# A change to a kernel

A Trainium2 kernel in Tile. Each change is traced through the code before it is run; then its result is given, and at the end why.

## The reference

~~~python
import numpy as np
import jax
import jax.numpy as jnp
def _softmax(x, axis=-1):
    return jax.nn.softmax(x, axis=axis)
def _gelu(x):
    return jax.nn.gelu(x, approximate=True)
def _silu(x):
    return jax.nn.silu(x)
def _sigmoid(x):
    return jax.nn.sigmoid(x)
def _layernorm(x, axis=-1, eps=1e-05):
    m = jnp.mean(x, axis=axis, keepdims=True)
    v = jnp.var(x, axis=axis, keepdims=True)
    return (x - m) / jnp.sqrt(v + eps)
def _scatter_add(tgt, idx, src, axis=0):
    return tgt.at[idx].add(src)
def _segment_sum(src, seg, n):
    return jax.ops.segment_sum(src, seg, n)
kernel_name = 'mk_macaron_d1_jaxref_r8_2f255a'
def setup_inputs(seed: int=0):
    np.random.seed(seed)
    _w = jnp.asarray
    def _L0_attn_setup():
        import jax, jax.numpy as jnp
        import numpy as np
        D_INNER = 256
        D_STATE = 16
        key = jax.random.key(seed)
        k1, k2 = jax.random.split(key)
        B, L = (4, 256)
        x = jax.random.normal(k1, (B, L, D_INNER), dtype=jnp.float32)
        A_init = jnp.arange(1, D_STATE + 1, dtype=jnp.float32)
        A_log = jnp.log(jnp.broadcast_to(A_init[None, :], (D_INNER, D_STATE)))
        D = jnp.ones((D_INNER,), dtype=jnp.float32)
        fan_in = D_INNER
        bound = 1.0 / np.sqrt(fan_in)
        W_xproj = jax.random.uniform(k2, (D_INNER + 2 * D_STATE, D_INNER), minval=-bound, maxval=bound, dtype=jnp.float32)
        return {'x': x, 'A_log': A_log, 'D': D, 'W_xproj': W_xproj}
    _L0_attn_in = _L0_attn_setup()
    def _L0_ffn_setup():
        import jax, jax.numpy as jnp
        import numpy as np
        E, TOPK, H, I, NSH = (8, 2, 256, 640, 2)
        B, S = (2, 128)
        key = jax.random.key(seed)
        ks = jax.random.split(key, 8)
        sc = 0.02
        return {'x': jax.random.normal(ks[0], (B, S, H), dtype=jnp.float32), 'w_router': jax.random.normal(ks[1], (E, H), dtype=jnp.float32), 'wg': jax.random.normal(ks[2], (E, I, H), dtype=jnp.float32) * sc, 'wu': jax.random.normal(ks[3], (E, I, H), dtype=jnp.float32) * sc, 'wd': jax.random.normal(ks[4], (E, H, I), dtype=jnp.float32) * sc, 'sg': jax.random.normal(ks[5], (NSH, I, H), dtype=jnp.float32) * sc, 'su': jax.random.normal(ks[6], (NSH, I, H), dtype=jnp.float32) * sc, 'sd': jax.random.normal(ks[7], (NSH, H, I), dtype=jnp.float32) * sc}
    _L0_ffn_in = _L0_ffn_setup()
    _d = {'L0_attn_x': _L0_attn_in['x'], 'L0_attn_A_log': _L0_attn_in['A_log'], 'L0_attn_D': _L0_attn_in['D'], 'L0_attn_W_xproj': _L0_attn_in['W_xproj'], 'L0_ffn_w_router': _L0_ffn_in['w_router'], 'L0_ffn_wg': _L0_ffn_in['wg'], 'L0_ffn_wu': _L0_ffn_in['wu'], 'L0_ffn_wd': _L0_ffn_in['wd'], 'L0_ffn_sg': _L0_ffn_in['sg'], 'L0_ffn_su': _L0_ffn_in['su'], 'L0_ffn_sd': _L0_ffn_in['sd']}
    _x0 = _d['L0_attn_x']
    _d['L0_attn_x'] = jax.random.normal(jax.random.fold_in(jax.random.key(seed), 1), (4, 256, 256), dtype=_x0.dtype)
    del _x0
    return _d
def reference(L0_attn_x, L0_attn_A_log, L0_attn_D, L0_attn_W_xproj, L0_ffn_w_router, L0_ffn_wg, L0_ffn_wu, L0_ffn_wd, L0_ffn_sg, L0_ffn_su, L0_ffn_sd):
    def _L0_attn_ref(x, A_log, D, W_xproj):
        import jax, jax.numpy as jnp
        import numpy as np
        D_INNER = 256
        D_STATE = 16
        Bsz, L, Dm = x.shape
        N = A_log.shape[1]
        x_proj = jnp.einsum('bld,ed->ble', x, W_xproj)
        dt = jax.nn.softplus(x_proj[..., :Dm])
        B_ssm = x_proj[..., Dm:Dm + N]
        C_ssm = x_proj[..., Dm + N:]
        A = -jnp.exp(A_log)
        def step(h, inp):
            x_t, dt_t, B_t, C_t = inp
            A_bar = jnp.exp(dt_t[..., None] * A)
            B_bar = dt_t[..., None] * B_t[:, None, :]
            h = A_bar * h + B_bar * x_t[..., None]
            y_t = jnp.einsum('bdn,bn->bd', h, C_t) + D * x_t
            return (h, y_t)
        xs = (jnp.swapaxes(x, 0, 1), jnp.swapaxes(dt, 0, 1), jnp.swapaxes(B_ssm, 0, 1), jnp.swapaxes(C_ssm, 0, 1))
        h0 = jnp.zeros((Bsz, Dm, N), dtype=x.dtype)
        _, ys = jax.lax.scan(step, h0, xs)
        return jnp.swapaxes(ys, 0, 1)
    def _L0_ffn_ref(x, w_router, wg, wu, wd, sg, su, sd):
        import jax, jax.numpy as jnp
        import numpy as np
        E, TOPK, H, I, NSH = (8, 2, 256, 640, 2)
        B, S = (2, 128)
        b, s, h = x.shape
        xt = x.reshape(-1, h)
        T = xt.shape[0]
        logits = jnp.einsum('th,eh->te', xt.astype(jnp.float32), w_router.astype(jnp.float32))
        scores = jax.nn.sigmoid(logits)
        topk_w, topk_i = jax.lax.top_k(scores, TOPK)
        topk_w = topk_w / jnp.sum(topk_w, axis=-1, keepdims=True)
        comb = jnp.zeros((T, E), dtype=xt.dtype)
        comb = comb.at[jnp.arange(T)[:, None], topk_i].add(topk_w.astype(xt.dtype))
        gate = jax.nn.silu(jnp.einsum('th,eih->tei', xt, wg))
        up = jnp.einsum('th,eih->tei', xt, wu)
        expert_out = jnp.einsum('tei,ehi->teh', gate * up, wd)
        out = jnp.einsum('te,teh->th', comb, expert_out)
        sgate = jax.nn.silu(jnp.einsum('th,jih->tji', xt, sg))
        sup = jnp.einsum('th,jih->tji', xt, su)
        out = out + jnp.einsum('tji,jhi->th', sgate * sup, sd)
        return out.reshape(b, s, h)
    x = L0_attn_x
    x = x + 0.5 * _L0_ffn_ref(_layernorm(x, axis=-1), L0_ffn_w_router, L0_ffn_wg, L0_ffn_wu, L0_ffn_wd, L0_ffn_sg, L0_ffn_su, L0_ffn_sd)
    x = x + _L0_attn_ref(_layernorm(x, axis=-1), L0_attn_A_log, L0_attn_D, L0_attn_W_xproj)
    x = x + 0.5 * _L0_ffn_ref(_layernorm(x, axis=-1), L0_ffn_w_router, L0_ffn_wg, L0_ffn_wu, L0_ffn_wd, L0_ffn_sg, L0_ffn_su, L0_ffn_sd)
    return x
_drawn_inputs = setup_inputs
def setup_inputs(seed=0):
    import zlib
    import numpy as np
    out = dict(_drawn_inputs(seed))
    spreads = {'L0_attn_D': (1.0, 0.2)}
    factors = {'L0_ffn_w_router': 4.585, 'L0_ffn_wg': 3.966, 'L0_ffn_wu': 3.882, 'L0_ffn_wd': 3.939}
    for name, (base, spread) in spreads.items():
        noise = np.random.default_rng([zlib.crc32(name.encode()), seed]).standard_normal(out[name].shape)
        drawn = base * np.exp(spread * noise) if base else spread * noise
        out[name] = jnp.asarray(drawn.astype(out[name].dtype))
    for name, factor in factors.items():
        out[name] = (out[name] * factor).astype(out[name].dtype)
    return out
~~~

## The kernel

This version passes the check below. Parts that the changes do not touch are left out, as marked.

~~~python
from contextlib import ExitStack, contextmanager
import concourse.bass as bass
import concourse.tile as tile
from concourse import mybir
from concourse.masks import make_identity
from concourse._compat import with_exitstack
F32 = mybir.dt.float32
F16 = mybir.dt.float16
I32 = mybir.dt.int32
AF = mybir.ActivationFunctionType
ALU = mybir.AluOpType
AX = mybir.AxisListType
PSUM = bass.MemoryType.PSUM
DRAM = bass.MemoryType.DRAM
P = 128
T = 1024
H = 256
E = 8
NSH = 2
I = 640
NI = I // P
G2 = 2 * I
NB = 4
NT = T // P
NS = 16
NMORE = (2 * T) // P - 1
NBLK = E + NMORE
ROW = 2 * H
SX = 2.0 ** 11
SW = 2.0 ** 8
SH = 2.0 ** 4
SGU = 1.0 / (SX * SW)
SHU = SH * SGU
SY = 0.5 / (SH * SW)
LMIN = -87.25
DPRE = 5
PLO = ()
LNACT = ()
BIG = 1.5 * P * 2.0 ** 23
S1N = 3
FIRST = (11, 4)
WIN = (40, 17, 17)
AHEAD = 4
FRONT = 2
LAG = 2
HTB = 4
RGU = 4
YB = 2
MIX = (10,10)
DS = 3, (3, 4)
DW = 1, (2, 2)
SB = (2, 3, 1, 1)
HB = 3
BB = 3
NAB = 2
NUSUAL = 12
ALIAS = {"kv": "r_gt", "hotb": "r_eq", "bs": "r_pr", "mp": "r_gt", "nbk": "r_gt"}
CHUNKS = ((0, 256), (512, 256), (1024, 128))
PASSES = ((0, 0), (0, 1), (1, 0))
def _drain(g):
    for _ in g:
        pass
def _interleave(*gens):
    live = [[g, n, 0] for g, n in gens]
    while live:
        best = min(live, key=lambda s: s[2] / s[1])
        try:
            next(best[0])
            best[2] += 1
        except StopIteration:
            live.remove(best)
@with_exitstack
def kernel_body(ctx: ExitStack, tc: tile.TileContext, x, wgu, wd, wr, wx, alog, dvec, out):
    nc = tc.nc
    pool = lambda name, bufs, **kw: ctx.enter_context(tc.tile_pool(name=name, bufs=bufs, **kw))
# ... lines 76 to 78 left out
    sm = pool("small", 2)
    dp = pool("dram", 1, space=DRAM)
    w_s = wp.tile([P, NSH, 3, 2, G2], F16, name="w_s")
    w_r = wp.tile([P, E, 3, 2, G2], F16, name="w_r")
    xa = cp.tile([P, NT, H], F32, name="xa")
    x_t = x.rearrange("b (t p) h -> p (b t) h", p=P)
    out_r = out.rearrange("b l h -> (b l) h")
    def region(i):
        return w_s[:, i] if i < NSH else w_r[:, i - NSH]
    LAST = NSH + E - 1
    def load_expert(i, last):
        e = E + i if i < NSH else i - NSH
        srcs = wgu[e, :, 0], wgu[e, :, 1], wd[e].rearrange("p c h -> p (c h)")
        view = lambda j, n: region(j)[:, n].rearrange("p a c -> p (a c)").bitcast(F32)
        raws = [view(i + 1, n) for n in range(3)] if i < LAST else [view(i, 1), view(i, 2), last]
        for n in range(3) if i < LAST else (2, 0, 1):
            nc.sync.dma_start(raws[n], srcs[n])
            yield
        raws_of[i] = raws
    raws_of = {}
    def split_expert(i):
        for n, raw in enumerate(raws_of[i]):
            hi, lo = region(i)[:, n, 0], region(i)[:, n, 1]
            if (i, n) in PLO:
                nc.scalar.activation(raw, raw, AF.Copy, scale=SW)
# ... lines 104 to 112 left out
    wr_sb = cp.tile([P, 2, E], F32, name="wr_sb")
# ... lines 114 to 117 left out
    a_neg = cp.tile([P, 2, NS], F32, name="a_neg")
    nc.sync.dma_start(a_neg, alog)
    id32 = cp.tile([P, P], F32, name="id32")
    make_identity(nc, id32)
    id16 = cp.tile([P, P], F16, name="id16")
    nc.vector.tensor_copy(id16, id32)
    mhalf = cp.tile([P, 2], F32, name="mhalf")
    nc.vector.memset(mhalf, -0.5)
    ones16 = cp.tile([P, P], F16, name="ones16")
    nc.vector.memset(ones16, 1.0)
    tri16 = cp.tile([P, P], F16, name="tri16")
# ... lines 129 to 131 left out
    low = cp.tile([P, E, E], F16, name="low")
# ... lines 133 to 135 left out
    def iota(shape, pattern, base, mult, name):
        t = cp.tile(shape, F32, name=name)
        nc.gpsimd.iota(t, pattern, base=base, channel_multiplier=mult, allow_small_or_imprecise_dtypes=True)
        return t
# ... lines 140 to 143 left out
    row = cp.tile([P, P], F16, name="row")
    nc.gpsimd.iota(row, [[-1, P]], base=0, channel_multiplier=0, allow_small_or_imprecise_dtypes=True)
    chain = cp.tile([P, E * NT], F16, name="chain")
    nc.vector.memset(chain, 1.0)
    nc.vector.memset(chain.rearrange("p (e t) -> p e t", t=NT)[:, :, 0:1], 0.0)
    ones8 = cp.tile([P, E], F32, name="ones8")
    nc.vector.memset(ones8, 1.0)
    vals = cp.tile([P, 2, NT, E], F32, name="vals")
    xs = [dp.tile([T, ROW], F16, name=f"xs{f}") for f in range(2)]
    acc = [dp.tile([T + P, H], F32, name=f"acc{f}") for f in range(2)]
    bc_d = [dp.tile([2 * NS, 256], F32, name=f"bc_d{b}") for b in range(NB)]
    def layernorm(b, tg, scale=1.0):
        xn = sm.tile([P, 2, H], F32, tag="xn", name=f"xn_{tg}{b}", bufs=1)
        st = sm.tile([P, 2, 6], F32, tag="lnst", name=f"lnst_{tg}{b}")
        mv = sm.tile([P, 2, 2], F32, tag="lnmv", name=f"lnmv_{tg}{b}")
        rs = sm.tile([P, 2], F32, tag="lnrs", name=f"lnrs_{tg}{b}")
# ... lines 160 to 164 left out
        if tg in LNACT:
            nb = sm.tile([P, 2], F32, tag="lnnb", name=f"lnnb_{tg}{b}")
# ... lines 167 to 175 left out
    def transpose32(bank, xn, tg, b):
        pt = bank(f"pt32_{tg}{b}")
        for k in range(2):
            for i in range(2):
                nc.tensor.transpose(pt[:, k * 256 + i * P:k * 256 + (i + 1) * P],
                                    xn[:, i, k * P:(k + 1) * P], id32)
        xnT = sm.tile([P, 2, 256], F32, tag="xnT", name=f"xnT_{tg}{b}")
        nc.scalar.activation(xnT.rearrange("p k l -> p (k l)"), pt, AF.Copy)
        return xnT
    def split_tokens(rows, xn):
        for i in range(2):
            nc.scalar.activation(rows[:, i, 0:H], xn[:, i], AF.Copy)
            nc.gpsimd.tensor_tensor(rows[:, i, H:2 * H], xn[:, i], rows[:, i, 0:H], ALU.subtract)
    def shared_xT(bank, rows, tg, b):
        pt = bank(f"pt16_{tg}{b}", F16, 1024)
        for hl in range(2):
            for k in range(2):
                for i in range(2):
                    o = (hl * 2 + k) * 256 + i * P
                    c = hl * H + k * P
                    nc.tensor.transpose(pt[:, o:o + P], rows[:, i, c:c + P], id16)
        xT = xtp.tile([P, 2, 2, 256], F16, tag="xT", name=f"xT_{tg}{b}")
        nc.scalar.activation(xT.rearrange("p a k l -> p (a k l)"), pt, AF.Copy)
        return xT
    def logits(lg, o, xnT):
        for i in range(2):
            for k in range(2):
                nc.tensor.matmul(lg[:, o + i * E:o + (i + 1) * E], xnT[:, k, i * P:(i + 1) * P], wr_sb[:, k],
                                 start=k == 0, stop=k == 1)
    def routing(rp, f):
        new = lambda shape, s, dt: rp.tile(shape, dt, tag=f"q_{s}", name=f"{s}{f}", bufs=1)
        q = {"cum": new([P, NT, E] if f else [P, E * NT], "cum", F16), "sel": new([P, 2, NT, E], "sel", F16),
             "kk": new([P, 2, NT], "kk", F32), "val": new([P, 2, NT, 3], "val", F16),
             "nrf": new([P, 2, NT], "nrf", F16), "first": new([P, 2, NT], "first", F16)}
        if f:
            nc.vector.memset(q["cum"][:, NT - 1], 0.0)
            q["last"] = q["cum"][:, NT - 1]
        else:
            q["last"] = q["cum"].rearrange("p (e t) -> p e t", t=NT)[:, :, NT - 1]
            q["head"] = q["cum"].rearrange("p (e t) -> p e t", t=NT)[:, :, 1]
        nc.vector.tensor_copy(q["val"][:, :, :, 0], tok1)
        return q
    def route(rp, bank, lg, q, f, t0, nt):
        nm = lambda s: f"{s}_{f}_{t0}"
        tmp = lambda shape, s, dt=F32: rp.tile(shape, dt, tag=f"r_{s}", name=nm(s), bufs=1)
        N = nt * E
# ... lines 222 to 225 left out
        nc.scalar.activation(ex, ex, AF.Exp, scale=-1.0 / SX)
# ... lines 227 to 289 left out
    def finalize(rp, bank, q, f):
        nm = lambda s: f"{s}_{f}"
        new = lambda shape, s, dt=F32: sm.tile(shape, dt, tag=f"z_{s}", name=nm(s), bufs=1)
        tmp = lambda shape, s, dt=F32: rp.tile(shape, dt, tag=ALIAS.get(s, f"z_{s}"), name=nm(s), bufs=1)
# ... lines 294 to 296 left out
            nc.tensor.matmul(cnt[:, E:2 * E], ones16, q["head"], start=True, stop=True)
        hots = []
        for a in range(2):
            hot = rp.tile([P, NT, P], F16, tag="hh", name=nm(f"hot{a}"), bufs=HB)
# ... lines 301 to 311 left out
        nb = tmp([P, E], "nb")
        nc.vector.tensor_reduce(nb, nbk, AX.X, ALU.add)
        end = tmp([P, E], "end")
        nc.vector.tensor_tensor_scan(end, ones8, nb, 0.0, ALU.mult, ALU.add)
        nc.vector.tensor_tensor(nb, end, nb, ALU.subtract)
        bs = tmp([P, 2 * NT, E], "bs")
        nc.vector.tensor_tensor(bs, q["sel"].rearrange("p a t e -> p (a t) e"),
                                nb[:, None].to_broadcast([P, 2 * NT, E]), ALU.mult)
        bk = tmp([P, 2 * NT], "bk")
        nc.vector.tensor_reduce(bk, bs, AX.X, ALU.add)
        nc.vector.scalar_tensor_tensor(bk, bk, float(P), q["kk"].rearrange("p a t -> p (a t)"), ALU.mult, ALU.add)
        full = [P, 2 * NT, NMORE]
        nc.vector.tensor_tensor(hot[:, :, E:], bk.unsqueeze(2).to_broadcast(full),
                                jblk[:, None].to_broadcast(full), ALU.is_equal)
        full = [P, 2 * NT, 3, NBLK]
        kv = tmp(full, "kv", F16)
        nc.vector.tensor_tensor(kv, hot[:, :, None].to_broadcast(full),
                                q["val"].rearrange("p a t c -> p (a t) c").unsqueeze(3).to_broadcast(full),
                                ALU.mult)
        pm = bank(nm("pm"))
        for i in range(2 * NT):
            nc.tensor.matmul(pm[:, :3 * NBLK], hots[i // NT][:, i % NT],
                             kv[:, i].rearrange("p c j -> p (c j)"), start=i == 0, stop=i == 2 * NT - 1)
        le = tmp([1, NMORE, E], "le")
        full = [1, NMORE, E]
        nc.vector.scalar_tensor_tensor(le, end[0:1, None, :].to_broadcast(full), float(P),
                                       jblk[0:1, :, None].to_broadcast(full), ALU.mult, ALU.is_lt)
        bef = tmp([1, NMORE], "bef")
        nc.vector.tensor_reduce(bef, le, AX.X, ALU.add)
        be = new([1, NMORE], "be", I32)
        nc.vector.tensor_scalar(be, bef, float(E - 1), None, ALU.min)
        mp = tmp([P, 3, NBLK], "mp")
        nc.vector.tensor_copy(mp.rearrange("p c j -> p (c j)"), pm[:, :3 * NBLK])
        src = new([P, NBLK], "src", I32)
        nc.vector.tensor_scalar(src, mp[:, 0], -1.0, 0.0, ALU.add, ALU.max)
        wt = new([P, NBLK], "wt")
        nc.vector.tensor_tensor(wt, mp[:, 1], mp[:, 2], ALU.add)
        nc.vector.tensor_scalar(wt, wt, SY / SX, None, ALU.mult)
        pad = tmp([P, NBLK], "pad")
        nc.vector.tensor_scalar(pad, mp[:, 0], 0.5, dump, ALU.is_lt, ALU.mult)
        dst = new([P, NBLK], "dst", I32)
        nc.vector.tensor_tensor(dst, pad, src, ALU.add)
        used = new([1, 1], "used", I32)
        if f == 0:
            over = tmp([1, 1], "over")
            nc.vector.tensor_reduce(over, cnt[0:1, E:2 * E], AX.X, ALU.max)
            nc.vector.tensor_scalar(over, over, P + 0.5, float(2 * NBLK), ALU.is_gt, ALU.mult)
            nc.vector.tensor_tensor(used, over, end[0:1, E - 1:E], ALU.add)
        else:
            nc.vector.tensor_copy(used, end[0:1, E - 1:E])
        return be, src, dst, wt, used
    def expert(e):
        return e if isinstance(e, int) else bass.ds(e, 1)
    def block_load(rp, bank, plan, f, j):
        xb = rp.tile([P, ROW], F16, tag="xb", name=f"xb_{f}{j}", bufs=4)
        nc.gpsimd.indirect_dma_start(xb, None, xs[f][:, :], bass.IndirectOffsetOnAxis(plan[1][:, j:j + 1], 0))
        return xb
    def block_front(rp, plan, f, j, xb):
        xbT = rp.tile([P, 4, P], F16, tag="xbT", name=f"xbT_{f}{j}", bufs=3)
        nc.sync.dma_start_transpose(xbT, xb)
        return xbT
    def block_up(rp, bank, f, j, ev, xbT, hs, c):
        c0, w = CHUNKS[c]
        gu = bank("gu", f"gu_{f}{j}{c}")
        n = 0
        for k in range(2):
            for xi, wi in PASSES:
                nc.tensor.matmul(gu[:, :2 * w], xbT[:, xi * 2 + k],
                                 w_r[:, expert(ev), k, wi, c0:c0 + 2 * w],
                                 start=n == 0, stop=n == 5)
                n += 1
        sg = rp.tile([P, 256], F32, tag="sg", name=f"sg_{f}{j}{c}")
        nc.scalar.activation(sg[:, :w], gu[:, :w], AF.Silu, scale=SGU)
        nc.vector.scalar_tensor_tensor(sg[:, :w], gu[:, w:2 * w], SHU, sg[:, :w], ALU.mult, ALU.mult)
        hi, lo = (hs[:, q * I + c0 // 2:q * I + c0 // 2 + w] for q in range(2))
        nc.scalar.activation(hi, sg[:, :w], AF.Copy)
        nc.vector.tensor_tensor(lo, sg[:, :w], hi, ALU.subtract)
    def block_turn(rp, f, j, hs):
        hT = rp.tile([P, 2 * NI, P], F16, tag="hT", name=f"hT_{f}{j}", bufs=HTB)
        nc.sync.dma_start_transpose(hT, hs)
        return hT
    def block_down(rp, bank, plan, f, j, ev, hT):
        py = bank("y", f"py_{f}{j}")
        for c in range(NI):
            nc.tensor.matmul(py, hT[:, c], w_r[:, expert(ev), 2, :, c * H:(c + 1) * H],
                             start=c == 0, stop=False)
            nc.tensor.matmul(py[:, :H], hT[:, NI + c], w_r[:, expert(ev), 2, 0, c * H:(c + 1) * H],
                             start=False, stop=c == NI - 1)
        yo = rp.tile([P, H], F32, tag="yo", name=f"yo_{f}{j}")
        nc.scalar.activation(yo, py[:, :H], AF.Copy, scale=plan[3][:, j:j + 1])
        nc.vector.scalar_tensor_tensor(yo, py[:, H:], plan[3][:, j:j + 1], yo, ALU.mult, ALU.add)
        nc.gpsimd.indirect_dma_start(acc[f][:, :], bass.IndirectOffsetOnAxis(plan[2][:, j:j + 1], 0), yo, None,
                                     compute_op=ALU.add)
    def preload(plan, f):
        x2 = sm.tile([P, FRONT, ROW], F16, tag="xn", name=f"xb_{f}", bufs=1)
        t2 = sm.tile([P, FRONT, 4, P], F16, tag="xnT", name=f"xbT_{f}")
        for j in range(FRONT):
            nc.gpsimd.indirect_dma_start(x2[:, j], None, xs[f][:, :],
                                         bass.IndirectOffsetOnAxis(plan[1][:, j:j + 1], 0))
            nc.sync.dma_start_transpose(t2[:, j], x2[:, j])
        return {j: t2[:, j] for j in range(FRONT)}
    def run_blocks(rp, bank, plan, f, j0, j1, pre):
        xb = {j: block_load(rp, bank, plan, f, j) for j in range(j0 + len(pre), min(j0 + AHEAD, j1))}
        xbT = dict(pre) or {j: block_front(rp, plan, f, j, xb.pop(j)) for j in range(j0, min(j0 + FRONT, j1))}
        ev, hT = {}, {}
        for j in range(j0, j1 + LAG):
            if j < j1:
                ev[j] = j
                if j >= E:
                    ev[j] = nc.tensor.value_load(plan[0][0:1, j - E:j - E + 1], min_val=0, max_val=E - 1)
                hs = rp.tile([P, 2 * I], F16, tag="hs", name=f"hs_{f}{j}")
                for c in range(3):
                    block_up(rp, bank, f, j, ev[j], xbT[j], hs, c)
                hT[j] = block_turn(rp, f, j, hs)
            if j + FRONT < j1:
                xbT[j + FRONT] = block_front(rp, plan, f, j + FRONT, xb.pop(j + FRONT))
            if j + AHEAD < j1:
                xb[j + AHEAD] = block_load(rp, bank, plan, f, j + AHEAD)
            if j - LAG >= j0:
                block_down(rp, bank, plan, f, j - LAG, ev.pop(j - LAG), hT.pop(j - LAG))
            yield
    @contextmanager
    def block_pools(name, gu, y):
        with tc.tile_pool(name=f"rps{name}", bufs=1, space=PSUM) as rps, \
                tc.tile_pool(name=f"routed{name}", bufs=2) as rp:
            nbuf = {"gu": gu, "y": y}
            yield rp, lambda tag, name, dt=F32, w=512: rps.tile([P, w], dt, tag=tag, name=name, bufs=nbuf[tag])
    def rare(plan, f):
        used = nc.values_load(plan[4][0:1, 0:1], min_val=NMORE + 1 - E, max_val=NMORE + 2 * NBLK)
        with tc.If(used > NUSUAL):
            with block_pools(f"_{f}", 6, 2) as (rp, bank):
                _drain(run_blocks(rp, bank, plan, f, E, NBLK, {}))
            nc.vector.tensor_copy(plan[2][:, E:], dump.to_broadcast([P, NMORE]))
    def shared_ffn(sh, gub, yb, xT, f, b, tanh, depth, bufs):
        def up(s, c):
            gu = gub(f"sgu_{f}{b}{s}{c}")
            blk = min(c // 2, 2)
            w = CHUNKS[blk][1]
            go = CHUNKS[blk][0] + (c - 2 * blk) * P
            for q, o in enumerate((go, go + w)):
                n = 0
                for k in range(2):
                    for xi, wi in PASSES:
                        nc.tensor.matmul(gu[:, q * 256:(q + 1) * 256], w_s[:, s, k, wi, o:o + P],
                                         xT[:, xi, k], start=n == 0, stop=n == 5)
                        n += 1
            th = sh.tile([P, 256], F32, tag="sth", name=f"sth_{f}{b}{s}{c}", bufs=bufs[0])
            if tanh:
                nc.scalar.activation(th, gu[:, :256], AF.Tanh, scale=0.5 * SGU)
                nc.vector.scalar_tensor_tensor(th, th, 1.0, gu[:, :256], ALU.add, ALU.mult)
                nc.vector.scalar_tensor_tensor(th, th, 0.5 * SGU * SHU, gu[:, 256:], ALU.mult, ALU.mult)
            else:
                nc.scalar.activation(th, gu[:, :256], AF.Silu, scale=SGU)
                nc.vector.scalar_tensor_tensor(th, gu[:, 256:], SHU, th, ALU.mult, ALU.mult)
            hT = sh.tile([P, 2, 256], F16, tag="shT", name=f"shT_{f}{b}{s}{c}", bufs=bufs[1])
            nc.scalar.activation(hT[:, 0], th, AF.Copy)
            nc.gpsimd.tensor_tensor(hT[:, 1], th, hT[:, 0], ALU.subtract)
            return hT
        py = yb(f"spy_{f}{b}")
        def down(s, c, hT):
            for i in range(2):
                for n, (hi, wi) in enumerate(PASSES):
                    nc.tensor.matmul(py[:, i * H:(i + 1) * H], hT[:, hi, i * P:(i + 1) * P],
                                     w_s[:, s, 2, wi, c * H:(c + 1) * H],
                                     start=s == 0 and c == 0 and i == 0 and n == 0,
                                     stop=s == NSH - 1 and c == NI - 1 and n == 2, skip_group_check=True)
        pend = []
        for s in range(NSH):
            for c in range(NI):
                pend.append((s, c, up(s, c)))
                if len(pend) > depth:
                    down(*pend.pop(0))
# ... lines 484 to 486 left out
        xv = xa[:, 2 * b:2 * b + 2].rearrange("p t h -> p (t h)")
        nc.vector.scalar_tensor_tensor(xv, py, SY, xv, ALU.mult, ALU.add)
        yield
    def ssm_pre(ap, bank, dtxb, b):
        xn = layernorm(b, "s")
        xnT = transpose32(bank, xn, "s", b)
        yield
        pb = bank(f"pb_{b}")
        for k in range(2):
            nc.tensor.matmul(pb[:2 * NS, :256], wx_sb[:, k, H:], xnT[:, k], start=k == 0, stop=k == 1)
        bc = ap.tile([2 * NS, 256], F32, tag="bc", name=f"bc_{b}", bufs=1)
        nc.vector.tensor_copy(bc, pb[:2 * NS, :256])
        nc.sync.dma_start(bc_d[b], bc)
        yield
        pd = bank(f"pd_{b}")
        for m in range(2):
            for k in range(2):
                nc.tensor.matmul(pd[:, m * 256:(m + 1) * 256], wx_sb[:, k, m * P:(m + 1) * P], xnT[:, k],
                                 start=k == 0, stop=k == 1)
        dt = ap.tile([P, 2, 256], F32, tag="dt", name=f"dt_{b}")
        dtf = dt.rearrange("p m l -> p (m l)")
        nc.scalar.activation(dtf, pd, AF.Abs)
        nc.scalar.activation(dtf, dtf, AF.Exp, scale=-1.0)
        nc.scalar.activation(dtf, dtf, AF.Ln, bias=1.0)
        nc.vector.scalar_tensor_tensor(dtf, pd, 0.0, dtf, ALU.max, ALU.add)
        yield
        dtx = dtxb(f"dtx_{b}")
        nc.vector.tensor_tensor(dtx, dtf, xnT.rearrange("p m l -> p (m l)"), ALU.mult)
        return dt, dtx, xnT
    def ssm_slices(ap, abb, py, b, dt, dtx, xnT):
        def head(n):
            bb = ap.tile([P, 256], F32, tag="bb", name=f"bb_{b}{n}", bufs=BB)
            cb = ap.tile([P, 256], F32, tag="cb", name=f"cb_{b}{n}", bufs=BB)
            nc.sync.dma_start(bb, bc_d[b][n:n + 1].to_broadcast([P, 256]))
            nc.sync.dma_start(cb, bc_d[b][NS + n:NS + n + 1].to_broadcast([P, 256]))
            ab = abb[n % len(abb)]
            for m in range(2):
                nc.scalar.activation(ab[:, m * 256 + 1:(m + 1) * 256], dt[:, m, 1:], AF.Exp,
                                     scale=a_neg[:, m, n:n + 1])
            hh = ap.tile([P, 2, 256], F32, tag="hh", name=f"hh_{b}{n}", bufs=HB)
            nc.vector.tensor_tensor(hh, dtx.rearrange("p (m l) -> p m l", m=2),
                                    bb[:, None].to_broadcast([P, 2, 256]), ALU.mult)
            return hh, cb, ab
        for m in range(2):
            nc.scalar.activation(xnT[:, m], xnT[:, m], AF.Copy, scale=d_sb[:, m:m + 1])
        nc.tensor.matmul(py, id32, xnT.rearrange("p m l -> p (m l)"), start=True, stop=False)
        nxt = head(0)
        for n in range(NS):
            hh, cb, ab = nxt
            if n + 1 < NS:
                nxt = head(n + 1)
            hf = hh.rearrange("p m l -> p (m l)")
            nc.vector.tensor_tensor_scan(hf, ab, hf, 0.0, ALU.mult, ALU.add)
            nc.gpsimd.tensor_tensor(hh, hh, cb[:, None].to_broadcast([P, 2, 256]), ALU.mult)
            nc.tensor.matmul(py, id32, hf, start=False, stop=n == NS - 1)
            yield
    def ssm_post(op, bank, py, b):
        yT = op.tile([P, 2, 256], F32, tag="io", name=f"yT_{b}", bufs=1)
        nc.scalar.activation(yT.rearrange("p m l -> p (m l)"), py, AF.Copy)
        pt = bank(f"pty_{b}")
        for i in range(2):
            for m in range(2):
                nc.tensor.transpose(pt[:, i * 256 + m * P:i * 256 + (m + 1) * P],
                                    yT[:, m, i * P:(i + 1) * P], id32)
        xv = xa[:, 2 * b:2 * b + 2].rearrange("p t h -> p (t h)")
        nc.vector.tensor_tensor(xv, pt, xv, ALU.add)
    xT1 = {}
    with tc.tile_pool(name="aps", bufs=1, space=PSUM) as aps, tc.tile_pool(name="stage", bufs=1) as stp:
        mk = lambda tag, bufs: (lambda name, dt=F32, w=512: aps.tile([P, w], dt, tag=tag, name=name, bufs=bufs))
        bank, gub, yb, rbank = mk("t", SB[0]), mk("gu", SB[1]), mk("y", SB[2]), mk("r", SB[3])
        lg = mk("lg", 1)("lg_0")
        rows = stp.tile([P, NT, ROW], F16, name="rows0")
        q0 = routing(stp, 0)
        plans = []
        pres = []
        zero = stp.tile([P, P], F32, name="zero")
        nc.gpsimd.memset(zero, 0.0)
        xn = layernorm(0, "f0", SX)
        split_tokens(rows[:, 0:2], xn)
        nc.sync.dma_start(xs[0][0:2 * P].rearrange("(t p) c -> p t c", p=P), rows[:, 0:2])
        xT1[0] = shared_xT(bank, rows[:, 0:2], "f0", 0)
        for i in range(LAST):
            _drain(load_expert(i, None))
        last = load_expert(LAST, stp.tile([P, G2], F32, name="raw"))
        next(last)
        wx_sb = cp.tile([P, 2, H + 2 * NS], F32, name="wx_sb")
        d_sb = cp.tile([P, 2], F32, name="d_sb")
        def dispatch0():
            logits(lg, 0, transpose32(bank, xn, "f0", 0))
            yield
            for b in range(1, NB):
                xb = layernorm(b, "f0", SX)
                split_tokens(rows[:, 2 * b:2 * b + 2], xb)
                nc.sync.dma_start(xs[0][2 * b * P:(2 * b + 2) * P].rearrange("(t p) c -> p t c", p=P),
                                  rows[:, 2 * b:2 * b + 2])
                logits(lg, 2 * b * E, transpose32(bank, xb, "f0", b))
                yield
            route(stp, rbank, lg, q0, 0, 0, NT)
            nc.scalar.activation(a_neg, a_neg, AF.Exp)
            nc.gpsimd.tensor_scalar(a_neg, a_neg, -1.0, 1.0, ALU.mult, ALU.mult)
            yield
            plans.append(finalize(stp, rbank, q0, 0))
            pres.append(preload(plans[0], 0))
            yield
        def s1():
            for b in range(S1N):
                if b:
                    xT1[b] = shared_xT(bank, rows[:, 2 * b:2 * b + 2], "f0", b)
                yield from shared_ffn(stp, gub, yb, xT1[b], 0, b, False, *DS)
            for b in range(S1N, NB):
                xT1[b] = shared_xT(bank, rows[:, 2 * b:2 * b + 2], "f0", b)
            yield
        def splits():
            for i in range(LAST):
                for n, _ in enumerate(split_expert(i)):
                    if i == LAST - 1 and n:
                        next(last, None)
                    yield
            _drain(last)
            nc.sync.dma_start(acc[0].rearrange("(p j) (g h) -> p (j g) h", p=P, g=2),
                              zero[:, None, :].to_broadcast([P, 2 * NT + 2, P]))
            yield from split_expert(LAST)
            nc.sync.dma_start(wx_sb, wx)
            nc.sync.dma_start(d_sb, dvec)
            nc.sync.dma_start(acc[1][T:T + P].rearrange("p (g h) -> p g h", g=2),
                              zero[:, None, :].to_broadcast([P, 2, P]))
        d0 = dispatch0()
        for _ in range(DPRE):
            next(d0)
        sp = splits()
        for _ in range(3):
            next(sp)
        _interleave((s1(), S1N * 11), (d0, 1000), (sp, 30))
    rare(plans[0], 0)
    mid = ExitStack()
    ops = mid.enter_context(tc.tile_pool(name="ops", bufs=1, space=PSUM))
    op = mid.enter_context(tc.tile_pool(name="op", bufs=2))
    pbank = lambda name, dt=F32, w=512: ops.tile([P, w], dt, tag="p", name=name)
    dtxb = lambda name, dt=F32, w=512: ops.tile([P, w], dt, tag="dtx", name=name)
    state = {}
    def combine(b):
        ra = op.tile([P, 2, H], F32, tag="io", name=f"ra_{b}", bufs=1)
        nc.sync.dma_start(ra, acc[0][2 * b * P:(2 * b + 2) * P].rearrange("(t p) h -> p t h", p=P))
        xv = xa[:, 2 * b:2 * b + 2]
        nc.vector.tensor_tensor(xv, ra, xv, ALU.add)
    def pre(b):
        combine(b)
        yield
        state[b] = yield from ssm_pre(op, pbank, dtxb, b)
    with block_pools("0", RGU, YB) as (rp, bank):
        blocks = run_blocks(rp, bank, plans[0], 0, 0, E + NUSUAL, pres[0])
        for _ in range(E + LAG):
            next(blocks)
        p0 = pre(0)
        _interleave((blocks, MIX[0]), (p0, MIX[1]))
    with tc.tile_pool(name="cps", bufs=1, space=PSUM) as cps, tc.tile_pool(name="ssm", bufs=2) as ap:
        mk = lambda tag, bufs: (lambda name, dt=F32, w=512: cps.tile([P, w], dt, tag=tag, name=name, bufs=bufs))
        bank, gub, yb, pyb, rbank = mk("t", 1), mk("gu", 2), mk("y", 1), mk("py", 1), mk("r", 1)
        abb = [ap.tile([P, 512], F32, name=f"ab{i}", bufs=1) for i in range(NAB)]
        for ab in abb:
            nc.vector.memset(ab.rearrange("p (m l) -> p m l", m=2)[:, :, 0:1], 0.0)
        q1 = routing(ap, 1)
        def slices(b):
            py = pyb(f"ppy_{b}")
            yield from ssm_slices(ap, abb, py, b, *state[b])
            ssm_post(op, bank, py, b)
            yield
        def prep(b):
            xn = layernorm(b, "f1", SX)
            xnT = transpose32(bank, xn, "f1", b)
            rows = ap.tile([P, 2, ROW], F16, tag="rows", name=f"rows1_{b}", bufs=1)
            lg = rbank(f"lg_1{b}")
            logits(lg, 0, xnT)
            split_tokens(rows, xn)
            yield
            xT1[b] = shared_xT(bank, rows, "f1", b)
            yield
            nc.sync.dma_start(xs[1][2 * b * P:(2 * b + 2) * P].rearrange("(t p) c -> p t c", p=P), rows)
            route(ap, bank, lg, q1, 1, 2 * b, 2)
            if b == NB - 1:
                plans.append(finalize(ap, bank, q1, 1))
                pres.append(preload(plans[1], 1))
            yield
        def s2(b):
            if b < 0:
                yield from shared_ffn(ap, gub, yb, xT1[NB + b], 0, NB + b, True, *DW)
            else:
                yield from prep(b)
                yield from shared_ffn(ap, gub, yb, xT1[b], 1, b, True, *DW)
                nc.sync.dma_start(acc[1][2 * b * P:(2 * b + 2) * P].rearrange("(t p) h -> p t h", p=P),
                                    xa[:, 2 * b:2 * b + 2])
                yield
        early = [s2(b) for b in range(S1N - NB, -1)]
        def ahead():
            for g in early:
                yield from g
        _drain(ahead())
        for b in range(NB):
            def chain(b=b):
                yield from slices(b)
            gens = [(chain(), WIN[1]), (s2(b - 1), WIN[2])]
            if b + 1 < NB:
                gens.insert(0, (pre(b + 1), WIN[0]))
            _interleave(*gens)
        _drain(s2(NB - 1))
    mid.close()
    rare(plans[1], 1)
    with block_pools("1", 6, 2) as (rp, bank):
        _drain(run_blocks(rp, bank, plans[1], 1, 0, E + NUSUAL, pres[1]))
    nc.sync.dma_start(out_r.rearrange("(p r) h -> p (r h)", p=P), acc[1][0:T].rearrange("(p r) h -> p (r h)", p=P))
def _layout(inputs):
    import numpy as np
    g = {k[3:]: np.asarray(v) for k, v in inputs.items()}
    wg = np.concatenate([g["ffn_wg"], g["ffn_sg"]]).transpose(0, 2, 1)
# ... lines 701 to 705 left out
    wd = np.concatenate([g["ffn_wd"], g["ffn_sd"]]).transpose(0, 2, 1)
    wd = wd.reshape(E + NSH, NI, P, H).transpose(0, 2, 1, 3)
    halves = lambda a: a.reshape((2, P) + a.shape[1:]).swapaxes(0, 1)
    arrays = {
# ... lines 710 to 716 left out
    }
    return {k: np.ascontiguousarray(v) for k, v in arrays.items()}
def build(arrays):
    import concourse.bacc as bacc
    nc = bacc.Bacc("TRN2", target_bir_lowering=False, num_devices=1)
    args = [nc.dram_tensor(k, a.shape, mybir.dt.from_np(a.dtype), kind="ExternalInput").ap()
            for k, a in arrays.items()]
    args.append(nc.dram_tensor("out", (NB, 256, H), F32, kind="ExternalOutput").ap())
    with tile.TileContext(nc, schedule_with_timeline_sim=True) as tc:
        kernel_body(tc, *args)
    return nc
def kernel(**inputs):
    from concourse.bass_utils import run_bass_kernel_spmd
    arrays = _layout(inputs)
    nc = build(arrays)
    r = run_bass_kernel_spmd(nc, [arrays], core_ids=[0])
    return r.results[0]["out"]
~~~

## The check

Each version is built for the chip and then run in the instruction-level simulator with its race detector on. The run must end, and the outputs must be finite and agree with the reference within bounds. A version can fail by a data race, a semaphore race, a deadlock, NaN or inf, wrong values, a read of memory that it has not written, or a refusal by the build. The simulator fills memory that was never written with NaN and refuses most reads of bytes that still belong to an earlier tile. Tile gives a tile its slot at its first write; tiles of one tag take their slots in the order in which the code first writes them, while other ready work may be reordered; a deadlock over slots is found when the kernel is built. The race detector takes semaphore waits and drains, with what follows from them, as order. Queue order serves between TensorE's matmuls and transposes, except in the row-tile case below; on another engine it does not order a compute instruction's write after an earlier compute instruction's read, whatever the distance. It also counts as data races, when nothing orders them, two engines on one PSUM bank and 32-partition quadrant, reads included; two matmuls from different row tiles of one tiling mode into one bank and quadrant; and two Pool instructions in which different Q7 cores both read or both write the same 16 partitions, the cores being counted from each operand's start partition. A wait on an engine's compute instruction covers its earlier compute instructions. Most reads of SBUF or PSUM bytes last written under another tensor's name are refused, padding included.

## Change 1, to the kernel above

~~~diff
--- before.py
+++ after.py
@@ -43,10 +43,12 @@
 AHEAD = 4
 FRONT = 2
 LAG = 2
-HTB = 4
-RGU = 4
-YB = 2
-MIX = (10,10)
+BUFS = ((2, 2, 2, 2, 1), (4, 3, 2, 3, 2))
+G0 = (4, 1)
+SS0 = (2, 1, 1, 1)
+MIX = (10, 10)
+SKIP = 0
+LOP = ()
 DS = 3, (3, 4)
 DW = 1, (2, 2)
 SB = (2, 3, 1, 1)
@@ -360,17 +362,25 @@
         else:
             nc.vector.tensor_copy(used, end[0:1, E - 1:E])
         return be, src, dst, wt, used
+    def gated(th, gate, up, tanh):
+        if tanh:
+            nc.scalar.activation(th, gate, AF.Tanh, scale=0.5 * SGU)
+            nc.vector.scalar_tensor_tensor(th, th, 1.0, gate, ALU.add, ALU.mult)
+            nc.vector.scalar_tensor_tensor(th, th, 0.5 * SGU * SHU, up, ALU.mult, ALU.mult)
+        else:
+            nc.scalar.activation(th, gate, AF.Silu, scale=SGU)
+            nc.vector.scalar_tensor_tensor(th, up, SHU, th, ALU.mult, ALU.mult)
     def expert(e):
         return e if isinstance(e, int) else bass.ds(e, 1)
     def block_load(rp, bank, plan, f, j):
-        xb = rp.tile([P, ROW], F16, tag="xb", name=f"xb_{f}{j}", bufs=4)
+        xb = rp.tile([P, ROW], F16, tag="xb", name=f"xb_{f}{j}", bufs=BUFS[f][0])
         nc.gpsimd.indirect_dma_start(xb, None, xs[f][:, :], bass.IndirectOffsetOnAxis(plan[1][:, j:j + 1], 0))
         return xb
     def block_front(rp, plan, f, j, xb):
-        xbT = rp.tile([P, 4, P], F16, tag="xbT", name=f"xbT_{f}{j}", bufs=3)
+        xbT = rp.tile([P, 4, P], F16, tag="xbT", name=f"xbT_{f}{j}", bufs=BUFS[f][1])
         nc.sync.dma_start_transpose(xbT, xb)
         return xbT
-    def block_up(rp, bank, f, j, ev, xbT, hs, c):
+    def block_up(rp, bank, f, j, ev, xbT, hs, c, tanh):
         c0, w = CHUNKS[c]
         gu = bank("gu", f"gu_{f}{j}{c}")
         n = 0
@@ -381,13 +391,12 @@
                                  start=n == 0, stop=n == 5)
                 n += 1
         sg = rp.tile([P, 256], F32, tag="sg", name=f"sg_{f}{j}{c}")
-        nc.scalar.activation(sg[:, :w], gu[:, :w], AF.Silu, scale=SGU)
-        nc.vector.scalar_tensor_tensor(sg[:, :w], gu[:, w:2 * w], SHU, sg[:, :w], ALU.mult, ALU.mult)
+        gated(sg[:, :w], gu[:, :w], gu[:, w:2 * w], tanh)
         hi, lo = (hs[:, q * I + c0 // 2:q * I + c0 // 2 + w] for q in range(2))
         nc.scalar.activation(hi, sg[:, :w], AF.Copy)
-        nc.vector.tensor_tensor(lo, sg[:, :w], hi, ALU.subtract)
+        (nc.gpsimd if tanh and c in LOP else nc.vector).tensor_tensor(lo, sg[:, :w], hi, ALU.subtract)
     def block_turn(rp, f, j, hs):
-        hT = rp.tile([P, 2 * NI, P], F16, tag="hT", name=f"hT_{f}{j}", bufs=HTB)
+        hT = rp.tile([P, 2 * NI, P], F16, tag="hT", name=f"hT_{f}{j}", bufs=BUFS[f][3])
         nc.sync.dma_start_transpose(hT, hs)
         return hT
     def block_down(rp, bank, plan, f, j, ev, hT):
@@ -397,7 +406,7 @@
                              start=c == 0, stop=False)
             nc.tensor.matmul(py[:, :H], hT[:, NI + c], w_r[:, expert(ev), 2, 0, c * H:(c + 1) * H],
                              start=False, stop=c == NI - 1)
-        yo = rp.tile([P, H], F32, tag="yo", name=f"yo_{f}{j}")
+        yo = rp.tile([P, H], F32, tag="yo", name=f"yo_{f}{j}", bufs=BUFS[f][4])
         nc.scalar.activation(yo, py[:, :H], AF.Copy, scale=plan[3][:, j:j + 1])
         nc.vector.scalar_tensor_tensor(yo, py[:, H:], plan[3][:, j:j + 1], yo, ALU.mult, ALU.add)
         nc.gpsimd.indirect_dma_start(acc[f][:, :], bass.IndirectOffsetOnAxis(plan[2][:, j:j + 1], 0), yo, None,
@@ -410,7 +419,7 @@
                                          bass.IndirectOffsetOnAxis(plan[1][:, j:j + 1], 0))
             nc.sync.dma_start_transpose(t2[:, j], x2[:, j])
         return {j: t2[:, j] for j in range(FRONT)}
-    def run_blocks(rp, bank, plan, f, j0, j1, pre):
+    def run_blocks(rp, bank, plan, f, j0, j1, pre, tanh=NBLK):
         xb = {j: block_load(rp, bank, plan, f, j) for j in range(j0 + len(pre), min(j0 + AHEAD, j1))}
         xbT = dict(pre) or {j: block_front(rp, plan, f, j, xb.pop(j)) for j in range(j0, min(j0 + FRONT, j1))}
         ev, hT = {}, {}
@@ -419,9 +428,9 @@
                 ev[j] = j
                 if j >= E:
                     ev[j] = nc.tensor.value_load(plan[0][0:1, j - E:j - E + 1], min_val=0, max_val=E - 1)
-                hs = rp.tile([P, 2 * I], F16, tag="hs", name=f"hs_{f}{j}")
+                hs = rp.tile([P, 2 * I], F16, tag="hs", name=f"hs_{f}{j}", bufs=BUFS[f][2])
                 for c in range(3):
-                    block_up(rp, bank, f, j, ev[j], xbT[j], hs, c)
+                    block_up(rp, bank, f, j, ev[j], xbT[j], hs, c, j >= tanh)
                 hT[j] = block_turn(rp, f, j, hs)
             if j + FRONT < j1:
                 xbT[j + FRONT] = block_front(rp, plan, f, j + FRONT, xb.pop(j + FRONT))
@@ -456,13 +465,7 @@
                                          xT[:, xi, k], start=n == 0, stop=n == 5)
                         n += 1
             th = sh.tile([P, 256], F32, tag="sth", name=f"sth_{f}{b}{s}{c}", bufs=bufs[0])
-            if tanh:
-                nc.scalar.activation(th, gu[:, :256], AF.Tanh, scale=0.5 * SGU)
-                nc.vector.scalar_tensor_tensor(th, th, 1.0, gu[:, :256], ALU.add, ALU.mult)
-                nc.vector.scalar_tensor_tensor(th, th, 0.5 * SGU * SHU, gu[:, 256:], ALU.mult, ALU.mult)
-            else:
-                nc.scalar.activation(th, gu[:, :256], AF.Silu, scale=SGU)
-                nc.vector.scalar_tensor_tensor(th, gu[:, 256:], SHU, th, ALU.mult, ALU.mult)
+            gated(th, gu[:, :256], gu[:, 256:], tanh)
             hT = sh.tile([P, 2, 256], F16, tag="shT", name=f"shT_{f}{b}{s}{c}", bufs=bufs[1])
             nc.scalar.activation(hT[:, 0], th, AF.Copy)
             nc.gpsimd.tensor_tensor(hT[:, 1], th, hT[:, 0], ALU.subtract)
@@ -513,17 +516,17 @@
         dtx = dtxb(f"dtx_{b}")
         nc.vector.tensor_tensor(dtx, dtf, xnT.rearrange("p m l -> p (m l)"), ALU.mult)
         return dt, dtx, xnT
-    def ssm_slices(ap, abb, py, b, dt, dtx, xnT):
+    def ssm_slices(ap, abb, py, b, dt, dtx, xnT, bufs=(HB, BB, BB)):
         def head(n):
-            bb = ap.tile([P, 256], F32, tag="bb", name=f"bb_{b}{n}", bufs=BB)
-            cb = ap.tile([P, 256], F32, tag="cb", name=f"cb_{b}{n}", bufs=BB)
+            bb = ap.tile([P, 256], F32, tag="bb", name=f"bb_{b}{n}", bufs=bufs[1])
+            cb = ap.tile([P, 256], F32, tag="cb", name=f"cb_{b}{n}", bufs=bufs[2])
             nc.sync.dma_start(bb, bc_d[b][n:n + 1].to_broadcast([P, 256]))
             nc.sync.dma_start(cb, bc_d[b][NS + n:NS + n + 1].to_broadcast([P, 256]))
             ab = abb[n % len(abb)]
             for m in range(2):
                 nc.scalar.activation(ab[:, m * 256 + 1:(m + 1) * 256], dt[:, m, 1:], AF.Exp,
                                      scale=a_neg[:, m, n:n + 1])
-            hh = ap.tile([P, 2, 256], F32, tag="hh", name=f"hh_{b}{n}", bufs=HB)
+            hh = ap.tile([P, 2, 256], F32, tag="hh", name=f"hh_{b}{n}", bufs=bufs[0])
             nc.vector.tensor_tensor(hh, dtx.rearrange("p (m l) -> p m l", m=2),
                                     bb[:, None].to_broadcast([P, 2, 256]), ALU.mult)
             return hh, cb, ab
@@ -540,6 +543,11 @@
             nc.gpsimd.tensor_tensor(hh, hh, cb[:, None].to_broadcast([P, 2, 256]), ALU.mult)
             nc.tensor.matmul(py, id32, hf, start=False, stop=n == NS - 1)
             yield
+    def scan_coefs(ap, n):
+        abb = [ap.tile([P, 512], F32, name=f"ab{i}", bufs=1) for i in range(n)]
+        for ab in abb:
+            nc.vector.memset(ab.rearrange("p (m l) -> p m l", m=2)[:, :, 0:1], 0.0)
+        return abb
     def ssm_post(op, bank, py, b):
         yT = op.tile([P, 2, 256], F32, tag="io", name=f"yT_{b}", bufs=1)
         nc.scalar.activation(yT.rearrange("p m l -> p (m l)"), py, AF.Copy)
@@ -633,18 +641,23 @@
         combine(b)
         yield
         state[b] = yield from ssm_pre(op, pbank, dtxb, b)
-    with block_pools("0", RGU, YB) as (rp, bank):
-        blocks = run_blocks(rp, bank, plans[0], 0, 0, E + NUSUAL, pres[0])
+    with block_pools("0", *G0) as (rp, bank), tc.tile_pool(name="ssm0", bufs=1) as ap, \
+            tc.tile_pool(name="ssm0p", bufs=1, space=PSUM) as aps:
+        blocks = run_blocks(rp, bank, plans[0], 0, 0, E + NUSUAL, pres[0], E + LAG + SKIP)
         for _ in range(E + LAG):
             next(blocks)
-        p0 = pre(0)
-        _interleave((blocks, MIX[0]), (p0, MIX[1]))
+        abb = scan_coefs(ap, SS0[3])
+        def ssm0():
+            yield from pre(0)
+            py = aps.tile([P, 512], F32, name="ppy_0")
+            yield from ssm_slices(ap, abb, py, 0, *state[0], bufs=SS0[:3])
+            ssm_post(op, pbank, py, 0)
+            yield
+        _interleave((ssm0(), MIX[1]), (blocks, MIX[0]))
     with tc.tile_pool(name="cps", bufs=1, space=PSUM) as cps, tc.tile_pool(name="ssm", bufs=2) as ap:
         mk = lambda tag, bufs: (lambda name, dt=F32, w=512: cps.tile([P, w], dt, tag=tag, name=name, bufs=bufs))
         bank, gub, yb, pyb, rbank = mk("t", 1), mk("gu", 2), mk("y", 1), mk("py", 1), mk("r", 1)
-        abb = [ap.tile([P, 512], F32, name=f"ab{i}", bufs=1) for i in range(NAB)]
-        for ab in abb:
-            nc.vector.memset(ab.rearrange("p (m l) -> p m l", m=2)[:, :, 0:1], 0.0)
+        abb = scan_coefs(ap, NAB)
         q1 = routing(ap, 1)
         def slices(b):
             py = pyb(f"ppy_{b}")
@@ -676,15 +689,13 @@
                 nc.sync.dma_start(acc[1][2 * b * P:(2 * b + 2) * P].rearrange("(t p) h -> p t h", p=P),
                                     xa[:, 2 * b:2 * b + 2])
                 yield
-        early = [s2(b) for b in range(S1N - NB, -1)]
+        early = [s2(b) for b in range(S1N - NB, 0)]
         def ahead():
             for g in early:
                 yield from g
-        _drain(ahead())
-        for b in range(NB):
-            def chain(b=b):
-                yield from slices(b)
-            gens = [(chain(), WIN[1]), (s2(b - 1), WIN[2])]
+        _interleave((ahead(), FIRST[0]), (pre(1), FIRST[1]))
+        for b in range(1, NB):
+            gens = [(slices(b), WIN[1]), (s2(b - 1), WIN[2])]
             if b + 1 < NB:
                 gens.insert(0, (pre(b + 1), WIN[0]))
             _interleave(*gens)
~~~

### Trace

**1. Hunks in order.**
- Constants: `HTB`, `RGU`, `YB` go. `BUFS`, `G0`, `SS0`, `SKIP`, `LOP` come.
- `gated`: the SiLU and tanh forms of the gate become one helper, used by `block_up` and `shared_ffn`.
- `block_load`, `block_front`, `block_turn`, `yo` and `hs` take slot counts from `BUFS[f]`. `run_blocks` gains `tanh`.
- `ssm_slices` takes `bufs` for tags `hh`, `bb`, `cb`. `scan_coefs` makes the `ab` tiles.
- Phase 0: pools `ssm0` and `ssm0p` are opened, and all of batch 0's scan runs beside the routed blocks.
- Later phase: `early` now holds `s2(-1)`, interleaved with `pre(1)`, and the loop starts at b=1.

The bodies of `layernorm`, `route`, `finalize`, `shared_ffn`, `split_expert` and `_layout` are partly left out and are not guessed at.

**2. PSUM and SBUF in phase 0.** `ops` has tags `p` and `dtx`, 2 banks. `G0` gives gu 4 and y 1. `ppy_0` adds 1, total 8, which is all the banks.
Routed pool before, per partition: xb 4096, xbT 3072, sg 2048, hs 5120, hT 10240, yo 2048 = 26624 B.
After: 2048 + 2048 + 2048 + 5120 + 5120 + 1024 = 17408 B. `ssm0` adds hh 4096, bb 1024, cb 1024, ab 2048 = 8192 B. The sum is 25600 B, below the old figure, so space is settled.

**3. Does `gated` compute the same value, with legal operands?** silu(s·g) = 0.5·s·g·(1 + tanh(0.5·s·g)). The lines give `(th + 1.0) * gate`, then `th * (0.5*SGU*SHU) * up`, which equals silu·SHU·up. Each Vector instruction has one PSUM tensor input (`gate` or `up`) beside SBUF `th`, within the Trainium skill's limit of one PSUM tensor input per VectorE instruction. For c=2, w=128, and the slices agree. `LOP` is empty, so the subtraction stays on Vector. Blocks j >= 10 use tanh; `rare` keeps the default `NBLK` = 23, hence SiLU.

**4. Can the smaller slot counts lock?**
xb with 2 slots, main run: `range(0 + 2, 4)` loads xb2 and xb3. At j=0 the transpose reads xb2, then xb4 is loaded. That is free of a cycle.
In `rare`, `pre` is empty, so xb8 to xb11 are loaded before any transpose in code order. xb10 waits for the transpose of xb8, which needs only xb8 and an xbT slot; both are available, and the transpose may be taken as ready work.
hT with 2 slots: at j=2 `block_turn` writes hT2 while hT0 and hT1 are live. It waits for `block_down(0)`, written later, which needs hT0 and the y bank and nothing from hT2. At j=12 the same holds with hT10. At the tail, j=20 and 21 only run downs.
yo with one slot waits for the previous scatter, which is independent of it. No cycle appears.

**5. Does `combine(0)` read `acc[0]` too early?** `_interleave((ssm0(), ...), (blocks, ...))` now advances `ssm0` first. Ten `next(blocks)` calls have run j=0..9, and `j - LAG` covers downs 0..7, the first block of each expert. Batch 0 is tokens 0..255. `used` is raised by `over` when `cnt` of `q["head"]` exceeds P, and then `rare` handles the extra blocks first and redirects their `dst` to `dump`. So down 8, which the earlier order put ahead of the read, is not needed.

**6. Later ordering.** `pre(1)` follows all blocks and fills `state[1]` before `slices(1)`. `s2(-1)` runs once, in `early`. `s2(0)` runs at b=1, after `ssm_post(op, pbank, py, 0)`. `pty_0` takes the `p` bank after `pd_0`. `ppy_0` appears only once, since the loop begins at 1. The name `ab0` occurs in two pools; names such as `hs_010` already occur both in the `rare` pool and in the main one.

**7. The scan with `SS0 = (2, 1, 1, 1)`.** cb has one slot: head(1) writes `cb_01` before the Pool multiply reads `cb_00` in code order. Does that block? The DMA of `cb_01` waits for the multiply; the multiply needs the scan of slice 0, which needs `hh`, `ab` and nothing of `cb_01`. bb's slot is freed by the hh multiply inside the same head. hh has two slots, for slice n and slice n+1. No lock.

**8. Is `ab` protected in the same way?** `scan_coefs(ap, SS0[3])` makes one tile, so `len(abb)` = 1 and `ab = abb[n % len(abb)]` is always abb[0]. It is not a fresh tile per slice, so no slot wait guards it; its accesses follow code order. By hand:
- `nxt = head(0)`: Scalar writes abb[0][1:256] and [257:512] = exp(dt·a_neg[0]).
- n=0: `hh, cb, ab = nxt`, then `nxt = head(1)` writes exp(dt·a_neg[1]) into the same abb[0]. Only then comes `tensor_tensor_scan(hf, ab, hf, ...)` for slice 0. The recorded dependency makes this scan wait for head(1)'s write, so it reads state 1's decay.
- n=7: head(8) has overwritten abb[0] before scan 7, which uses a_neg[8].
- n=15: `n + 1 < NS` is false, no head runs, and scan 15 uses its own decay.

With `NAB = 2`, head(n+1) wrote the other tile, so the later batches remain right. In batch 0, fifteen of sixteen states scan with the next state's decay.

**9. Size of the error.** The reference has A = -(n+1), assuming the left-out layout carries A_log as the passing version does. For n=0 with dt near softplus(0) = 0.69, the decay should be about 0.50 and becomes about 0.25. For n=1, 0.25 becomes 0.125. B and C have standard deviation near 0.58, so the missing history in y is a noticeable fraction of the token's own contribution, across all 256 tokens of batch 0. It passes through `ssm_post` into `xa`, then into the second router and FFN. That is far beyond rounding. All numbers stay finite: the zero columns come from `scan_coefs`' memset and the decays lie below 1.

**10. Is it a race instead?** Scalar's write and Vector's read of abb[0] are in one tracked tile, so semaphores order them, each scan n before head(n+2)'s write and after head(n+1)'s. The order is definite and the content wrong.

**11. Weighing.** Space, banks, slot counts, the early combine and the tanh form all close. The single `ab` tile combined with the one-ahead `head(n + 1)` is certain on every schedule and raises no build or detector error. The forecast is a run that ends with finite outputs that disagree with the reference, batch 0 first. The remaining doubt is a slot deadlock unseen in step 4.

Verdict before the run: it gives wrong values (chance of passing: 3 in 100).

### Result

The version gave wrong values.

~~~text
output 0 (4, 256, 256): relative error 3.555e-02 (under 2e-2 is asked for); farthest at (0, 44, 43): 5.687687873840332 for 9.492781639099121
~~~

## Trying a fix

Step 8 found it: with `SS0[3]` = 1, `head(n + 1)` overwrites `ab` before scan n. The 3.555e-02 error and 5.6877 for 9.4928 at (0, 44, 43), in batch 0, fit that. Scanning first costs no space; the later batches share `ssm_slices`.

~~~diff
--- before.py
+++ after.py
@@ -537,8 +537,8 @@
         for n in range(NS):
             hh, cb, ab = nxt
+            hf = hh.rearrange("p m l -> p (m l)")
+            nc.vector.tensor_tensor_scan(hf, ab, hf, 0.0, ALU.mult, ALU.add)
             if n + 1 < NS:
                 nxt = head(n + 1)
-            hf = hh.rearrange("p m l -> p (m l)")
-            nc.vector.tensor_tensor_scan(hf, ab, hf, 0.0, ALU.mult, ALU.add)
             nc.gpsimd.tensor_tensor(hh, hh, cb[:, None].to_broadcast([P, 2, 256]), ALU.mult)
             nc.tensor.matmul(py, id32, hf, start=False, stop=n == NS - 1)
~~~

Each scan now precedes in code the exponentials that refill its tile, so Tile makes the Scalar write wait for the scan and state n keeps its own decay, with one `ab` tile or two. No tile, bank or byte is added. Slots stay free of a cycle: `cb` of slice n+1 waits only for the multiply of slice n, which needs nothing from that head. A second numerical fault behind the first remains a small risk. Chance of passing: 93 in 100.

The patched version passed the check.

The pass confirms that scan order was the fault, and that the moved lines build and bring no race or slot deadlock; the patched version was not run on a chip. The patch cures it: each scan reads its own decay. It gives up writing `head(n + 1)` ahead of scan n, for batches 1 to 3 too, although their two `ab` tiles did not need that. `SS0` and the other counts of the change stay.

## Why change 1 failed

The rule comes from the code: a producer written one iteration ahead, before the previous iteration's consumer, needs two buffers when the tile is allocated once and shared. The tags `hh`, `bb` and `cb` get a new tile per slice, so slot waits guard them; `ab` does not. The passing kernel had `NAB = 2`.

A chip would be harmed too (not run): the wrong order is in the program itself and semaphores enforce it.

The trace in hindsight. The forecast was right, and by the true cause. Step 8 decided it. One phrase in step 9 is false: "across all 256 tokens of batch 0". The state starts at zero and column 0 of `ab` is zeroed, so token 0 has no history to decay; at most 255 tokens are touched. The space and bank sums in step 2 recount correctly. Step 5 rests partly on the left-out lines of `route` and `finalize` for what `head` counts, and step 9 on `_layout`. The run ended, which settles the slot doubt of step 4 for this build. The patched version keeps the same `BUFS`, `G0` and early `combine(0)`, and passes with them.

To carry over. When a change sets the number of tiles in a list allocated once and indexed by `n % len(...)`, compare it with how many iterations ahead the producer is written before the consumer. Slot waits do not protect such a tile, and tracked dependencies faithfully order the wrong value into place.
